# A change to a kernel

A Trainium2 kernel in raw Bass. Each change is traced through the code before it is run; then its result is given, and at the end why.

## The inputs

The reference program's inputs, by name, type and shape:

~~~text
L0_attn_a_hidden_states: float32 [2, 1024, 256]
L0_attn_a_Wq: float32 [256, 256]
L0_attn_a_bq: float32 [256]
L0_attn_a_Wk: float32 [256, 256]
L0_attn_a_bk: float32 [256]
L0_attn_a_Wv: float32 [256, 256]
L0_attn_a_bv: float32 [256]
L0_attn_a_Wo: float32 [256, 256]
L0_attn_a_bo: float32 [256]
L0_attn_b_wq: float32 [256, 256]
L0_attn_b_wk: float32 [256, 64]
L0_attn_b_wv: float32 [256, 64]
L0_attn_b_wo: float32 [256, 256]
L0_ffn_w_gate: float32 [256, 1024]
L0_ffn_w_up: float32 [256, 1024]
L0_ffn_w_down: float32 [1024, 256]
~~~

## The kernel

This version passes the check below. Parts that the changes do not touch are left out, as marked.

~~~python
from contextlib import ExitStack
import concourse.bass as bass
from concourse import mybir
F32 = mybir.dt.float32
BF16 = mybir.dt.bfloat16
ALU = mybir.AluOpType
ACT = mybir.ActivationFunctionType
AX = mybir.AxisListType
P = 128
BATCH, SEQ, D = 2, 1024, 256
TOKENS = BATCH * SEQ
TILES = TOKENS // P
BT = SEQ // P
DK = D // P
HEADS, HD = 32, 8
KV_HEADS = 8
WINDOW = 128
MASK = -10000000000.0
SCALE = 1.0 / float(HD) ** 0.5
EPS = 1e-5
INNER = 1024
BANK = 512
HALF = SEQ // BANK
GH = 4
GPB = HEADS // GH
GROUPS = BATCH * GPB
PARTS = 3
BLOCKS = 6
RUNS = ((0, 3), (3, 2), (5, 1))
ROWS = HD * BLOCKS
PAR = 64
UNITS = HALF * BT
CHUNKS = GH * BT
CPH = CHUNKS // HALF
LAG = 2
PRING = 4
CH = TOKENS // BANK
CT = BANK // P
BAND_AT = 7 * P
AREA = 23552
TWO_ONES = (1.0019378662109375, -1.0058441162109375)
VW = 32
def masked_blocks(unit):
    qh, kt = divmod(unit, BT)
    return [(kind, kt + kind - qh * (BANK // P)) for kind in (0, 1)
            if kt + kind < BT and (kt + kind) // (BANK // P) == qh]
def chunk_of(c):
    qh, r = divmod(c, CPH)
    head, qt = divmod(r, BT // HALF)
    return qh, head, qt
SLOTS = GH * UNITS + HALF
S_BANKS = (0, 1, 7)
def slot_of(u, head, ahead=True):
    return 1 + GH * u + head + (u > LAG) + (u > BT + LAG and ahead)
def turn_slot(g, qh):
    if qh:
        return GH * (LAG + 1) + 1
    return 0 if isinstance(g, int) and g == 0 else GH * (BT + LAG + 1) + 2 - SLOTS
MASKED_UNITS = [u for u in range(UNITS) if masked_blocks(u)]
MPG = len(MASKED_UNITS)
def hybrid_kernel(nc, x_in, wq_a, bq_a, wk_a, bk_a, wv_a, bv_a, wo_a, bo_a,
                  wq_b, wk_b, wv_b, wo_b, w_gate, w_up, w_down, out):
    ctx = ExitStack()
    with ctx:
        def sb(name, shape, dt=F32):
            return ctx.enter_context(nc.sbuf_tensor(name, shape, dt))
        def sem(name):
            return ctx.enter_context(nc.semaphore(name))
        def dram(name, shape, dt):
            return nc.dram_tensor(name, shape, dt, kind="Internal").ap()
# ... lines 71 to 98 left out
        vsb = sb("vsb", [P, GROUPS, BT, GH * HD])
        mneg = sb("mneg", [P, HALF, CPH])
        mres1 = sb("mres1", [P, HALF, CPH])
        mres2 = sb("mres2", [P, HALF, CPH])
        nought = sb("nought", [P, HALF, CPH])
        mparts = sb("mparts", [P, HALF, 2, PARTS, CPH // 2], BF16)
        k_max_b = sb("k_max_b", [P, 2, BANK], BF16)
        mT = sb("mT", [CPH * PARTS, HALF, P], BF16)
        sums = sb("sums", [P, BATCH, 2 * P])
        isums = sb("isums", [P, BATCH, 2 * P])
        area = sb("area", [P, AREA])
        def carve(at, shape, dt):
            n = 1
            for size in shape:
                n *= size
            end = at + n * (4 if dt == F32 else 2) // 4
            assert end <= AREA, end
            v = area[:, at:end]
            if dt != F32:
                v = v.bitcast(dt)
            names = "abcd"[:len(shape)]
            return v.rearrange("p (" + " ".join(names) + ") -> p " + " ".join(names),
                               **dict(zip(names, shape))), end
        probs, at = carve(0, [PRING, GH, BANK], F32)
        ctx_sb, at = carve(at, [HALF, BANK], F32)
        k_max, at = carve(at, [2, GH, BANK], BF16)
        k_st_at = at
# ... lines 126 to 159 left out
        def xn_of(k, c):
            return xn_b if k == 2 and c >= 2 else xn
        psum = ctx.enter_context(nc.psum_tensor("psum", [P, 8, BANK], F32))
        PV_BANK = 6
# ... lines 164 to 168 left out
        stacks_stored = [sem(f"stacks_stored{i}") for i in range(10)]
        max_loaded = [sem(f"max_stack_loaded{i}") for i in range(2)]
        st_loaded = [sem(f"stack_loaded{i}") for i in range(2)]
        mrow_stored = sem("mrow_stored")
        mrow_loaded = sem("mrow_loaded")
        ctx_stored = sem("ctx_stored")
        sums_loaded = sem("sums_loaded")
        inv_stored = sem("inv_stored")
        ctx_loaded = [sem(f"ctx_loaded{i}") for i in range(2)]
        out_stored = sem("out_stored")
        const_ready = sem("const_ready")
        const_step, ones_set, vaug_set = sem("const_step"), sem("ones_set"), sem("vaug_set")
        ln_stats, ln_mv, ln_sd, ln_rstd, ln_xn = (sem(s) for s in ("ln_stats", "ln_mv", "ln_sd", "ln_rstd", "ln_xn"))
        ln_tr, ln_evac = sem("ln_tr"), sem("ln_evac")
        proj_ready, hi_done, rest_done, mid_done, lo_done = (
            sem(s) for s in ("proj_ready", "hi_done", "rest_done", "mid_done", "lo_done"))
        v_ready, v_done = sem("v_ready"), sem("v_done")
        vaug_ready = sem("vaug_ready")
        max_ready, max_used = sem("max_ready"), sem("max_used")
        split_done, mparts_ready = sem("split_done"), sem("mparts_ready")
        mT_ready, slot_used = sem("mT_ready"), sem("slot_used")
        st_ready, masked, pv_done, ctx_copied = (
            sem(s) for s in ("st_ready", "masked", "pv_done", "ctx_copied"))
        isums_ready, ctxn_ready, o_ready = sem("isums_ready"), sem("ctxn_ready"), sem("o_ready")
        mask_started, max_started = sem("mask_started"), sem("max_started")
        x_biased, x_attended, x_fed = sem("x_biased"), sem("x_attended"), sem("x_fed")
        gate_ready, up_ready, silu_done, hid_done, mag_done, wins_done, tally_done, tally2_done, sparse_done, down_ready = (
            sem(s) for s in ("gate_ready", "up_ready", "silu_done", "hid_done", "mag_done", "wins_done",
                             "tally_done", "tally2_done", "sparse_done", "down_ready"))
        QUARTERS = [
            [(0, 0, P), (1, 0, P), (0, 1, P), (1, 1, P)],
            [(0, 0, P), (1, 0, KV_HEADS * HD), (0, 1, P)],
        ]
        PCH = [2 * len(q) for q in QUARTERS]
        PBASE = [0, BATCH * PCH[0]]
        VCH = [BT // 2, 1]
        VBASE = [0, BATCH * VCH[0]]
        V_BANKS = [[(4, 5), (6, 7)], [(4, 4), (7, 7)]]
        ORDER = [[(0, 0), (1, 0), (0, 1), (1, 1), (2, 0), (3, 0), (2, 1), (3, 1)],
                 [(0, 0), (1, 0), (2, 0), (0, 1), (1, 1), (2, 1)]]
        def proj_bank(a, b, i):
            if a == 1 and b == 0:
                return 6 + i % 2
            if a == 1:
                return (0, 1, 2, 0, 1, 0)[i]
            return i % 2 if b else i % 4
        def turned_banks(k, c):
            if k == 2 and c == 3:
                return (0, 1)
            return (2, 3) if (k == 2 and c == 2) or (k % 2 and c == 0) else (6, 7)
        O_BANKS = [(2, 3), (4, 5), (6, 7), (6, 7)]
        SD = 16 * len(RUNS)
        NQ = [len(q) for q in QUARTERS]
        QBASE = [0, BATCH * NQ[0]]
        w_a = [[wqkvo[0], wqkvo[1], wqkvo[2], wqkvo[3]], [wqo_b[0], wkv_b[0], wkv_b[1], wqo_b[1]]]
        STACK_DMAS = 64
        V_CHUNKS = [(9, 11, 13, 15), (CPH + 9,)]
        P_CHUNKS = [range(0, CPH, 2), range(CPH + 2, CPH + 8, 2)]
        P_FIRST = [0, HALF + 1]
        def in_feed(a, g, c):
            return a == 1 and isinstance(g, int) and g == 0 and c < CPH
        def max_bank(a, g, c):
            return 6 if in_feed(a, g, c) else 2 + 2 * (c % 2)
        def turn_bank(a, g, qh):
            return 6 if in_feed(a, g, CPH * qh) else S_BANKS[turn_slot(g, qh) % len(S_BANKS)]
        SLOT = [0, 1, 2, 3, 0, 1, 2, 3] + [4, 5, 9, 6, 7, 8]
        def stored(slot, pairs):
            return SD * SLOT[:pairs].count(slot)
        def loads(G, buf):
            return STACK_DMAS // 2 * (G - buf) + STACK_DMAS
        block = ctx.enter_context(nc.Block())
        @block.sync
        def _(sp):
            def load_x(c):
                b, half = divmod(c, HALF)
                sp.dma_start(x[:, c * CT:(c + 1) * CT, :],
                             x_in[b, half * BANK:(half + 1) * BANK].rearrange("(t p) d -> p t d", p=P)
                             ).then_inc(x_loaded[c], 16)
            load_x(0)
            load_x(1)
            for w, src in zip(wqkvo, (wq_a, wk_a)):
                sp.dma_start(w[:], src.rearrange("(k p) n -> p k n", p=P)).then_inc(w_loaded[0], 16)
            load_x(2)
            load_x(3)
            for w, src in zip(wqkvo[2:], (wv_a, wo_a)):
                sp.dma_start(w[:], src.rearrange("(k p) n -> p k n", p=P)).then_inc(w_loaded[0], 16)
            for i, src in enumerate((bq_a, bk_a)):
                sp.dma_start(bqk[:, i, :], src.rearrange("(m p) -> p m", p=P),
                             allow_slow_non_contiguous=True).then_inc(bias_loaded, 16)
            for dst, src in ((bv_rows, bv_a), (bo_rows, bo_a)):
                sp.dma_start(dst[:], src.rearrange("(o d) -> o d", o=1).to_broadcast((P, D))).then_inc(bias_loaded, 16)
            for w, src in zip((*wqo_b, *wkv_b), (wq_b, wo_b, wk_b, wv_b)):
# ... lines 261 to 265 left out
            def store_rows(a, b, j, lo, hi, done):
# ... lines 267 to 269 left out
                for q_part, (blk, many) in enumerate(RUNS):
                    if w == 0:
                        src = parts[SLOT[n]][lo:hi, q_part:q_part + 1, :].to_broadcast((hi - lo, many, SEQ))
                    else:
                        src = parts[SLOT[n]][lo:hi, 0:many, :]
                    to = slice(blk, blk + many)
                    if a == 1 and w == 1:
                        dst = k_stacks_b[b * GPB:(b + 1) * GPB, :, to, :].rearrange("g d k t -> (g d) k t")
                    else:
                        stacks = ((q_stacks, k_stacks), (q_stacks_b, None))[a][w]
                        dst = stacks[g0 + lo // (GH * HD):g0 + hi // (GH * HD), :, :, to, :].rearrange(
                            "g h d k t -> (g h d) k t")
                    sp.dma_start(dst, src).then_inc(done, 16)
            def split_whole(a, b, j):
                sp.wait_ge(lo_done, PBASE[a] + b * PCH[a] + ORDER[a].index((j, 1)) + 1)
# ... lines 285 to 299 left out
            def store_first_stacks():
                for j in range(2):
                    split_whole(0, 0, j)
                    store_rows(0, 0, j, 0, GH * HD, lead_stored)
                sp.wait_ge(lead_stored, 2 * SD)
                load_max_stack(0, 0, 0)
                for j in range(2):
                    store_rows(0, 0, j, GH * HD, P, stacks_stored[SLOT[j]])
                for j in range(2):
                    sp.wait_ge(stacks_stored[SLOT[j]], SD)
                load_max_stack(0, 1, 1)
            def load_max_rows(a, g, buf):
                for row_half in range(2):
                    lo = PAR * row_half
                    qs = (q_stacks, q_stacks_b)[a]
                    sp.dma_start(q_max[lo:lo + ROWS, buf, :, :],
                                 qs[g].rearrange("a d k t -> (d k) a t")).then_inc(max_loaded[buf], 16)
                    keys = slice(row_half * BANK, (row_half + 1) * BANK)
                    if a == 0:
                        sp.dma_start(k_max[lo:lo + ROWS, buf, :, :],
                                     k_stacks[g, :, :, :, keys].rearrange(
                                         "a d k t -> (d k) a t")).then_inc(max_loaded[buf], 16)
                    else:
                        sp.dma_start(k_max_b[lo:lo + ROWS, buf, :],
                                     k_stacks_b[g, :, :, keys].rearrange("d k t -> (d k) t")
                                     ).then_inc(max_loaded[buf], 16)
            def load_st_rows(a, g, buf):
                for par in range(2):
                    lo = PAR * par
                    qs = (q_stacks, q_stacks_b)[a]
                    sp.dma_start(q_st[lo:lo + ROWS, buf, :, :],
                                 qs[g, par::2].rearrange("a d k t -> (d k) a t")).then_inc(st_loaded[buf], 16)
                    if a == 0:
                        sp.dma_start(k_st[lo:lo + ROWS, buf, :, :],
                                     k_stacks[g, par::2].rearrange("a d k t -> (d k) a t")).then_inc(st_loaded[buf], 16)
                    else:
                        sp.dma_start(k_st[lo:lo + ROWS, buf, 0, :],
                                     k_stacks_b[g].rearrange("d k t -> (d k) t")).then_inc(st_loaded[buf], 16)
            def load_max_stack(a, g, buf):
                if not isinstance(g, int) or g >= 2 or a:
                    sp.wait_ge(max_ready, CHUNKS * (GROUPS * a + g - 1))
                load_max_rows(a, g, buf)
            def load_st_stack(a, g, buf):
                if not isinstance(g, int) or g >= 2 or a:
                    sp.wait_ge(st_ready, GH * UNITS * (GROUPS * a + g - 1))
                load_st_rows(a, g, buf)
            def move_max(a, g, buf, qh):
                n = HALF * (GROUPS * a + g) + qh
                sp.wait_ge(slot_used, SLOTS * (GROUPS * a + g) + turn_slot(g, qh) + 1)
                if not isinstance(g, int) or n >= 4:
                    sp.wait_ge(mrow_loaded, 32 * (n - 3))
                sp.dma_start(max_rows[buf, qh].rearrange("a c (i t) -> (a c i) t", t=P),
                             mT[:, qh, :]).then_inc(mrow_stored, 16)
                sp.wait_ge(mrow_stored, 16 * (n + 1))
                for par in range(2):
                    lo = PAR * par + ROWS
                    sp.dma_start(q_st[lo:lo + PARTS, buf, :, qh * BANK:(qh + 1) * BANK],
                                 max_rows[buf, qh, par].rearrange("c (i t) -> c i t", i=GH // 2)
                                 ).then_inc(mrow_loaded, 16)
            def store_ctx(a, g, qh):
                sp.wait_ge(ctx_copied, HALF * (GROUPS * a + g) + qh + 1)
                sp.dma_start(ctx_rows[a][g, :, :, qh * BANK:(qh + 1) * BANK], ctx_sb[:, qh, :]).then_inc(ctx_stored, 16)
            def group(a, g, buf, first=False, ahead=2):
                if ahead >= 1:
                    load_st_stack(a, g + 1, 1 - buf)
                if ahead >= 2:
                    load_max_stack(a, g + 2, buf)
                if not first:
                    store_ctx(a, g - 1, 1)
                move_max(a, g, buf, 1)
                store_ctx(a, g, 0)
                if ahead >= 1:
                    move_max(a, g + 1, 1 - buf, 0)
            def stored_all(a, batches):
                n = QBASE[a] + batches * NQ[a]
                for i in sorted(set(SLOT[QBASE[a]:n])):
                    sp.wait_ge(stacks_stored[i], stored(i, n))
            def store_inverses(a, b):
                sp.dma_start(sums[:, b, :],
                             ctx_rows[a][b * GPB:(b + 1) * GPB, :, HD, :].rearrange(
                                 "g i (s c) -> g i s c", c=2 * P)).then_inc(sums_loaded, 16)
                sp.wait_ge(isums_ready, BATCH * a + b + 1)
                sp.dma_start(inv_rows[a][b].rearrange("h (s c) -> h s c", c=2 * P),
                             isums[:, b, :]).then_inc(inv_stored, 16)
                sp.wait_ge(inv_stored, 16 * (BATCH * a + b + 1))
# ... lines 385 to 399 left out
            for a in range(2):
# ... lines 401 to 412 left out
                stored_all(a, BATCH)
                group(a, 0, 0, first=True)
                with sp.Fori(0, GPB // 2) as i:
                    group(a, 2 * i + 1, 1)
                    group(a, 2 * i + 2, 0)
                sp.wait_ge(ctx_stored, 16 * (HALF * (GROUPS * a + GPB) + 1))
                store_inverses(a, 0)
                with sp.Fori(GPB // 2, (GROUPS - 4) // 2) as i:
                    group(a, 2 * i + 1, 1)
                    group(a, 2 * i + 2, 0)
                group(a, GROUPS - 3, 1)
                group(a, GROUPS - 2, 0, ahead=1)
                sp.wait_ge(max_ready, CHUNKS * GROUPS * (a + 1))
                load_ctx(a, 0)
                group(a, GROUPS - 1, 1, ahead=0)
                store_ctx(a, GROUPS - 1, 1)
                sp.wait_ge(ctx_stored, 16 * HALF * GROUPS * (a + 1))
                store_inverses(a, 1)
                load_ctx(a, 1)
# ... lines 432 to 438 left out
        def _(pe):
# ... lines 440 to 456 left out
            def project_half(a, b, i):
# ... lines 458 to 465 left out
                else:
                    behind = 4 if a == 0 and b == 0 else 2
                    if n >= behind:
                        pe.wait_ge(rest_done, n - behind + 1)
                for k in range(DK):
                    mm = pe.matmul(psum[0:rows, proj_bank(a, b, i), :], w_a[a][w][:, k, m * P:m * P + rows],
                                   xnT[:, k, b * SEQ + half * BANK:b * SEQ + (half + 1) * BANK],
                                   start=(k == 0), stop=(k == DK - 1))
                mm.then_inc(proj_ready, 1)
            def project_v(a, b, v):
# ... lines 476 to 482 left out
                for t in range(per):
                    tok = b * SEQ + (v * per + t) * P
                    for k in range(DK):
                        mm = pe.matmul(psum[:, V_BANKS[a][b][v % 2], t * width:(t + 1) * width], xnT[:, k, tok:tok + P],
                                       w_a[a][2][:, k, :], start=(k == 0), stop=(k == DK - 1))
                mm.then_inc(v_ready, 1)
            def max_scores(a, g, buf, c):
                qh, head, qt = chunk_of(c)
                tile, n = qh * (BT // HALF) + qt, CHUNKS * (GROUPS * a + g) + c
                if c == 0:
                    pe.wait_ge(max_loaded[buf], loads(GROUPS * a + g, buf))
                    if in_feed(a, g, c):
                        pe.wait_ge(rest_done, PBASE[1] + PCH[1])
                if not isinstance(g, int) or n >= 2:
                    pe.wait_ge(max_used, n if in_feed(a, g, c) else n - 1)
                for half in (1, 0):
                    lo = PAR * half
                    mm = pe.matmul(psum[:, max_bank(a, g, c) + half, :],
                                   q_max[lo:lo + ROWS, buf, head, tile * P:(tile + 1) * P],
                                   k_max_b[lo:lo + ROWS, buf, :] if a else k_max[lo:lo + ROWS, buf, head, :],
                                   start=True, stop=True)
                mm.then_inc(max_ready, 1)
            def turn_max(a, g, qh):
                n = HALF * (GROUPS * a + g) + qh
                pe.wait_ge(mparts_ready, n + 1)
                slot = SLOTS * (GROUPS * a + g) + turn_slot(g, qh)
                if slot >= len(S_BANKS):
                    pe.wait_ge(slot_used, slot - len(S_BANKS) + 1)
                bank = psum[:, turn_bank(a, g, qh), :].bitcast(BF16)
                pe.transpose(bank[0:CPH * PARTS, 0:P], mparts[:, qh].rearrange("p a c i -> p (a c i)"),
                             ident_bf[:]).then_inc(mT_ready, 1)
            def scores(a, g, buf, u, head, ahead):
# ... lines 515 to 517 left out
                    pe.wait_ge(st_loaded[buf], loads(GROUPS * a + g, buf))
                if head == 0 and kt == 0:
                    pe.wait_ge(mrow_loaded, 32 * (HALF * (GROUPS * a + g) + qh + 1))
                if slot >= len(S_BANKS):
                    pe.wait_ge(slot_used, slot - len(S_BANKS) + 1)
                lo = PAR * (head % 2)
                pe.matmul(psum[:, S_BANKS[slot % len(S_BANKS)], :],
                          k_st[lo:lo + ROWS + PARTS, buf, 0 if a else head // 2, kt * P:(kt + 1) * P],
                          q_st[lo:lo + ROWS + PARTS, buf, head // 2, qh * BANK:(qh + 1) * BANK],
                          start=True, stop=True).then_inc(st_ready, 1)
            def times_v(a, g, buf, u, part, ahead):
                qh, kt = divmod(u, BT)
                if part == 0:
                    if a == 1 and u in MASKED_UNITS:
                        pe.wait_ge(masked, MPG * g + MASKED_UNITS.index(u) + 1)
                    else:
                        pe.wait_ge(slot_used, SLOTS * (GROUPS * a + g) + slot_of(u, GH - 1, ahead) + 1)
                    if u == 0:
                        pe.wait_ge(vaug_ready, GROUPS * a + g + 1)
                    if kt == 0 and HALF * (GROUPS * a + g) + qh:
                        pe.wait_ge(ctx_copied, HALF * (GROUPS * a + g) + qh)
                cols = slice(part * BANK // 2, (part + 1) * BANK // 2)
                for head in range(GH):
                    mm = pe.matmul(psum[head * VW:(head + 1) * VW, PV_BANK, cols], vaug[:, buf, kt, head, :],
                                   probs[:, u % PRING, head, cols], start=(kt == 0 and part == 0),
                                   stop=(kt == BT - 1), skip_group_check=True)
                if part == 1:
                    mm.then_inc(pv_done, 1)
            def group(a, g, buf, first=False, ahead=True):
                for u in range(UNITS):
                    if u == LAG + 1:
                        turn_max(a, g, 1)
                    if u == BT + LAG + 1 and ahead:
                        turn_max(a, g + 1, 0)
                    if not ahead and BT <= u < BT + CT:
                        project_tile(a, u - BT)
                    v = (u - LAG) % UNITS
                    of = (a, g, buf, v) if u >= LAG else (a, g - 1, 1 - buf, v)
                    for step in range(2):
                        scores(a, g, buf, u, 2 * step, ahead)
                        if ahead:
                            max_scores(a, g + 1, 1 - buf, 2 * u + step)
                        if u < LAG and first:
                            scores(a, g, buf, u, 2 * step + 1, ahead)
                        elif v % BT:
                            scores(a, g, buf, u, 2 * step + 1, ahead)
                            times_v(*of, step, ahead or u < LAG)
                        else:
                            if step:
                                times_v(*of, 0, ahead or u < LAG)
                                times_v(*of, 1, ahead or u < LAG)
                            scores(a, g, buf, u, 2 * step + 1, ahead)
            def project_tile(a, tile):
# ... lines 571 to 576 left out
                for m in range(DK):
                    mm = pe.matmul(psum[:, O_BANKS[c][pair], t % 2 * D:(t % 2 + 1) * D],
                                   ctxn[:, c % 2, m, t * P:(t + 1) * P], w_a[a][3][:, m, :],
                                   start=(m == 0), stop=(m == DK - 1))
                if t % 2:
                    mm.then_inc(o_ready, 1)
            def project_out(a, c):
                for t in range(4):
                    project_tile(a, 4 * c + t)
            def gate_up(f, c, h, leading=()):
                pe.wait_ge(ln_evac, 2 * (4 * (2 * f + 1) + c) + 2)
                for r in range(4):
                    n = 32 * f + 8 * c + 4 * h + r
                    cols = slice(h * 4 * P + r, (h + 1) * 4 * P, 4)
                    for w, base, done in ((wg, 0, gate_ready), (wu, 2, up_ready)):
                        if n >= 2:
                            pe.wait_ge(hid_done, n - 1)
                        for k in range(DK):
                            mm = pe.matmul(psum[:, base + r % 2, :], w[:, k, cols],
                                           xnT[:, k, c * BANK:(c + 1) * BANK], start=(k == 0), stop=(k == DK - 1))
                        mm.then_inc(done, 1)
                    if leading:
                        max_scores(1, 0, 0, leading[r])
            def down(f, c, first=0, last=INNER // P - 1, leading=()):
                half = INNER // P // 2
                pe.wait_ge(sparse_done, 8 * f + 2 * c + last // half + 1)
                if f == 0 and c == 2 and first == 0:
                    pe.wait_ge(v_done, VBASE[1] + VCH[1])
                for pair in range(2):
                    if c and first == 0:
                        pe.wait_ge(x_fed, 8 * f + 2 * (c - 1) + pair + 1)
                    for t in range(2):
                        tok = (2 * pair + t) * P
                        to = psum[:, 4 + pair, t * D:(t + 1) * D]
                        for i in range(first, last + 1):
                            mm = pe.matmul(to, hid[:, c % 2, i, tok:tok + P], wd[:, i, :],
# ... lines 613 to 660 left out
            for a in range(2):
# ... lines 662 to 666 left out
                gate_up(a, 0, 0)
                pe.wait_ge(ctx_copied, HALF * GROUPS * (a + 1))
                norm_transpose(2 * a + 1, 1)
                gate_up(a, 0, 1)
# ... lines 671 to 679 left out
                if a == 0:
# ... lines 681 to 694 left out
                    for i in range(3):
                        project_half(1, 1, i)
                    down(a, 3, first=INNER // P // 2, leading=range(12, 16))
                else:
                    down(a, 1)
                    gate_up(a, 2, 1)
# ... lines 701 to 703 left out
                    down(a, 3, last=INNER // P // 2 - 1)
                    down(a, 3, first=INNER // P // 2)
        @block.scalar
        def _(act):
            def norm(k, c):
                n, lo = 4 * k + c, c % 2 * CT
                act.wait_ge(ln_mv, n + 1)
                if n == 0:
                    act.wait_ge(const_ready, 1)
                act.activation(std[:, lo:lo + CT], mv[:, lo:lo + CT, 1], ACT.Sqrt, bias=eps[:]).then_inc(ln_sd, 1)
            def copy_transposed(k, c):
                n = 4 * k + c
                for tp in range(2):
                    act.wait_ge(ln_tr, 2 * n + tp + 1)
                    act.copy(xnT[:, :, (c * CT + 2 * tp) * P:(c * CT + 2 * tp + 2) * P].rearrange(
                        "p d (t c) -> p d t c", t=2),
                        psum[:, turned_banks(k, c)[tp], :].rearrange("p (t d c) -> p d t c", t=2, d=DK)
                    ).then_inc(ln_evac, 1)
            def split_step(a, b, i):
                if i < PCH[a]:
                    j, half = ORDER[a][i]
                    w, m, rows = QUARTERS[a][j]
                    n, s = PBASE[a] + b * PCH[a] + i, QBASE[a] + b * NQ[a] + j
                    if SLOT[s] in SLOT[:s] and half == 0:
                        act.wait_ge(stacks_stored[SLOT[s]], stored(SLOT[s], s))
                        act.wait_ge(lead_stored, 2 * SD)
                    if a == 1 and b == 0 and i == 0:
                        act.wait_ge(ctxn_ready, 4)
                    if a == 1 and b == 1 and i == 0:
                        act.wait_ge(wins_done, 3 * 8)
                    if a == 1 and b == 1 and j == 2 and half == 0:
                        for old in (4, 5):
                            act.wait_ge(stacks_stored[old], stored(old, s))
                    act.wait_ge(proj_ready, n + 1)
                    dst = parts[SLOT[s]][0:rows, 0, half * BANK:(half + 1) * BANK]
                    if a == 0:
                        act.activation(dst, psum[0:rows, proj_bank(a, b, i), :], ACT.Identity,
                                       bias=bqk[:, w, m:m + 1]).then_inc(hi_done, 1)
                    else:
                        act.copy(dst, psum[0:rows, proj_bank(a, b, i), :]).then_inc(hi_done, 1)
                if i:
                    j, half = ORDER[a][i - 1]
                    w, m, rows = QUARTERS[a][j]
                    n, s = PBASE[a] + b * PCH[a] + i - 1, QBASE[a] + b * NQ[a] + j
                    act.wait_ge(rest_done, n + 1)
                    act.copy(parts[SLOT[s]][0:rows, 1, half * BANK:(half + 1) * BANK],
                             resid[a][0:rows, n % 2, :]).then_inc(mid_done, 1)
            def exps(a, g, u, ahead):
                G = GROUPS * a + g
                if not isinstance(g, int) or UNITS * G + u >= PRING:
                    act.wait_ge(pv_done, UNITS * G + u - PRING + 1)
                for head in range(GH):
                    act.wait_ge(st_ready, GH * (UNITS * G + u) + head + 1)
                    act.activation(probs[:, u % PRING, head, :],
                                   psum[:, S_BANKS[slot_of(u, head, ahead) % len(S_BANKS)], :], ACT.Exp,
                                   scale=SCALE).then_inc(slot_used, 1)
            def copy_turned(a, g, qh):
                n = HALF * (GROUPS * a + g) + qh
                act.wait_ge(mT_ready, n + 1)
                if not isinstance(g, int) or n >= 2:
                    act.wait_ge(mrow_stored, 16 * (n - 1))
                bank = psum[:, turn_bank(a, g, qh), :].bitcast(BF16)
                act.copy(mT[:, qh, :], bank[0:CPH * PARTS, 0:P]).then_inc(slot_used, 1)
            def copy_ctx(a, g, qh):
                n = HALF * (GROUPS * a + g) + qh
                act.wait_ge(pv_done, UNITS * (GROUPS * a + g) + (qh + 1) * BT)
                if not isinstance(g, int) or n >= 2:
                    act.wait_ge(ctx_stored, 16 * (n - 1))
                act.copy(ctx_sb[:, qh, :], psum[:, PV_BANK, :]).then_inc(ctx_copied, 1)
            def group(a, g, first=False, ahead=True):
                for u in range(UNITS):
                    if u == LAG and not first:
                        copy_ctx(a, g - 1, 1)
                    if u == BT + LAG:
                        copy_ctx(a, g, 0)
                    if u == LAG + 1:
                        copy_turned(a, g, 1)
                    if u == BT + LAG + 1 and ahead:
                        copy_turned(a, g + 1, 0)
                    if first and a == 1 and u == BT:
                        stacks_out(a)
                    exps(a, g, u, ahead)
            def silu_and_size(f, c, h):
                if c == 0 and h == 0:
                    act.wait_ge(ctx_stored, 16 * HALF * GROUPS * (f + 1))
                for r in range(5):
                    n = 32 * f + 8 * c + 4 * h + r
                    if r < 4:
                        act.wait_ge(gate_ready, n + 1)
                        if n >= 2:
                            act.wait_ge(hid_done, n - 1)
                        act.activation(gated[:, r % 2, :], psum[:, r % 2, :], ACT.Silu).then_inc(silu_done, 1)
                    if r:
                        act.wait_ge(hid_done, n)
# ... lines 798 to 801 left out
            def stacks_out(a):
                n = QBASE[a] + BATCH * NQ[a]
                for i in sorted(set(SLOT[n - NQ[a]:n])):
                    act.wait_ge(stacks_stored[i], stored(i, n))
            def attend(a):
                if a == 0:
                    stacks_out(a)
                    copy_turned(a, 0, 0)
                group(a, 0, first=True)
                with act.Fori(0, (GROUPS - 2) // 2) as i:
                    group(a, 2 * i + 1)
                    group(a, 2 * i + 2)
                group(a, GROUPS - 1, ahead=False)
                norm(2 * a + 1, 0)
                copy_ctx(a, GROUPS - 1, 1)
            norm(0, 0)
            copy_transposed(0, 0)
# ... lines 819 to 871 left out
        def _(dve):
# ... lines 873 to 889 left out
            def scale(k, c):
                n, lo = 4 * k + c, c % 2 * CT
                dve.wait_ge(ln_sd, n + 1)
                if k == 2 and c == 2:
                    dve.wait_ge(stacks_stored[9], SD)
                dve.reciprocal(rstd[:, lo:lo + CT], std[:, lo:lo + CT]).then_inc(ln_rstd, 1)
                dve.wait_ge(ln_rstd, n + 1)
                for t in range(CT):
                    if n >= 2 and t % 2 == 0:
                        dve.wait_ge(ln_tr, 2 * (n - 2) + t // 2 + 1)
                    dve.tensor_scalar(xn_of(k, c)[:, lo + t, :], x[:, c * CT + t, :], mv[:, lo + t, 0:1],
                                      rstd[:, lo + t:lo + t + 1], ALU.subtract, ALU.mult).then_inc(ln_xn, 1)
            def norm(k, c):
                measure(k, c)
                scale(k, c)
            def copy_v(a, b, v):
                dve.wait_ge(v_ready, VBASE[a] + b * VCH[a] + v + 1)
                bank = psum[:, V_BANKS[a][b][v % 2], :]
                if a == 0:
                    dve.tensor_tensor(
                        vsb[:, b * GPB:(b + 1) * GPB, 2 * v:2 * v + 2, :].rearrange("p g k c -> p k g c"),
                        bank.rearrange("p (k g c) -> p k g c", k=2, g=GPB),
                        bv_rows[:].rearrange("p (o g c) -> p o g c", o=1, g=GPB).to_broadcast((P, 2, GPB, GH * HD)),
                        ALU.add).then_inc(v_done, 1)
                else:
                    dve.tensor_copy(
                        vsb[:, b * GPB:(b + 1) * GPB, :, 0:HD].rearrange("p g k c -> p k g c"),
                        bank.rearrange("p (k g c) -> p k g c", k=BT, g=GPB)).then_inc(v_done, 1)
            def split_step(a, b, i):
                if i < PCH[a]:
                    j, half = ORDER[a][i]
                    w, m, rows = QUARTERS[a][j]
                    n, s = PBASE[a] + b * PCH[a] + i, QBASE[a] + b * NQ[a] + j
                    dve.wait_ge(hi_done, n + 1)
                    hi = parts[SLOT[s]][0:rows, 0, half * BANK:(half + 1) * BANK]
                    if n >= 2:
                        dve.wait_ge(lo_done, n - 1)
                    if a == 0:
                        dve.scalar_tensor_tensor(out=resid[a][0:rows, n % 2, :], in0=psum[0:rows, proj_bank(a, b, i), :],
                                                 scalar=bqk[:, w, m:m + 1], in1=hi, op0=ALU.add,
                                                 op1=ALU.subtract).then_inc(rest_done, 1)
                    else:
                        dve.tensor_tensor(resid[a][0:rows, n % 2, :], psum[0:rows, proj_bank(a, b, i), :], hi,
                                          ALU.subtract).then_inc(rest_done, 1)
                if i:
                    j, half = ORDER[a][i - 1]
                    w, m, rows = QUARTERS[a][j]
                    n, s = PBASE[a] + b * PCH[a] + i - 1, QBASE[a] + b * NQ[a] + j
                    dve.wait_ge(mid_done, n + 1)
                    dve.tensor_tensor(parts[SLOT[s]][0:rows, 2, half * BANK:(half + 1) * BANK],
                                      resid[a][0:rows, n % 2, :],
                                      parts[SLOT[s]][0:rows, 1, half * BANK:(half + 1) * BANK],
                                      ALU.subtract).then_inc(lo_done, 1)
            def maxima(a, g, c):
                qh, head, qt = chunk_of(c)
                r = c % CPH
                G = GROUPS * a + g
                col = (head % 2) * (CPH // 2) + (head // 2) * (BT // HALF) + qt
                if r == 0 and (not isinstance(g, int) or G >= 1):
                    dve.wait_ge(mparts_ready, HALF * (G - 1) + qh + 1)
                dve.wait_ge(max_ready, CHUNKS * G + c + 1)
                bank = max_bank(a, g, c)
                slot = psum[:, bank:bank + 2, :].rearrange("p b c -> p (b c)")
                if a == 0:
                    dve.tensor_reduce(mneg[:, qh, col:col + 1], slot, AX.X, ALU.max, negate=True).then_inc(max_used, 1)
                else:
                    if not isinstance(g, int) or c >= 2 or g:
                        dve.wait_ge(max_used, CHUNKS * G + c - 1)
                    dve.sem_inc(max_started, 1)
                    at = BAND_AT - P * (qh * (BT // HALF) + qt)
                    dve.tensor_tensor_reduce(band_out[:, c % 2, :], slot, band[:, at:at + SEQ], 1.0, -3.0e38,
                                             ALU.add, ALU.max, mneg[:, qh, col:col + 1]).then_inc(max_used, 1)
            def group(a, g):
                for c in range(CHUNKS):
                    maxima(a, g + 1, c)
            def invert_sums(a, b):
                dve.wait_ge(sums_loaded, 16 * (BATCH * a + b + 1))
                dve.reciprocal(isums[:, b, :], sums[:, b, :]).then_inc(isums_ready, 1)
            def divide_ctx(a, c):
                dve.wait_ge(ctx_loaded[c % 2], 64 * (2 * a + c // 2 + 1))
                dve.tensor_tensor(ctxn[:, c % 2], ctxn[:, c % 2], inv[:, c % 2], ALU.mult).then_inc(ctxn_ready, 1)
            def add_attention(a, c):
                for pair in range(2):
                    n = 2 * c + pair
                    dve.wait_ge(o_ready, 8 * a + n + 1)
                    xs = x[:, 2 * n:2 * n + 2, :].rearrange("p t d -> p (t d)")
                    dve.tensor_tensor(xs, psum[:, O_BANKS[c][pair], :], xs, ALU.add).then_inc(x_attended, 1)
            def gated_product(f, c, h, r):
                n = 4 * (8 * f + 2 * c + h) + r
                if c >= 2 and h == 0 and r == 0:
                    dve.wait_ge(down_ready, 8 * f + 2 * (c - 1))
                dve.wait_ge(up_ready, n + 1)
                dve.wait_ge(silu_done, n + 1)
                dve.tensor_tensor(hid[:, c % 2, 4 * h + r, :], psum[:, 2 + r % 2, :], gated[:, r % 2, :],
                                  ALU.mult).then_inc(hid_done, 1)
            def hidden(f, c, h, follower=None, begun=0, leading=(), between=(), splits=(), scaled=()):
# ... lines 986 to 1030 left out
                for i in splits[2:]:
                    split_step(1, 0, i)
            def add_down(f, c, leading=()):
                for pair in range(2):
                    if leading:
                        maxima(1, 0, leading[2 * pair])
                    dve.wait_ge(down_ready, 8 * f + 2 * c + pair + 1)
                    xs = x[:, 4 * c + 2 * pair:4 * c + 2 * pair + 2, :]
                    dve.tensor_tensor(xs, psum[:, 4 + pair, :].rearrange("p (t d) -> p t d", t=2), xs,
                                      ALU.add).then_inc(x_fed, 1)
                    if leading:
                        maxima(1, 0, leading[2 * pair + 1])
            def attend(a):
                for c in range(CPH * a, CHUNKS):
                    maxima(a, 0, c)
                    if a == 1 and c == CPH:
                        scale(2, 3)
                    if c in P_CHUNKS[a] or c - 2 in P_CHUNKS[a]:
                        split_step(a, 1, P_FIRST[a] + (c - P_CHUNKS[a][0]) // 2)
                    if c - 1 in V_CHUNKS[a]:
                        copy_v(a, 1, V_CHUNKS[a].index(c - 1))
                group(a, 0)
                with dve.Fori(0, GPB // 2) as i:
                    group(a, 2 * i + 1)
                    group(a, 2 * i + 2)
                invert_sums(a, 0)
                with dve.Fori(GPB // 2, (GROUPS - 2) // 2) as i:
                    group(a, 2 * i + 1)
                    group(a, 2 * i + 2)
                divide_ctx(a, 0)
                divide_ctx(a, 1)
            norm(0, 0)
            norm(0, 1)
            norm(0, 2)
            dve.wait_ge(bias_loaded, 64)
            for i in range(4):
                split_step(0, 0, i)
            norm(0, 3)
            for i in range(4, PCH[0] + 1):
                split_step(0, 0, i)
            for v in range(VCH[0]):
                copy_v(0, 0, v)
            for a in range(2):
                attend(a)
                if a == 0:
                    dve.wait_ge(x_biased, 1)
                add_attention(a, 0)
                norm(2 * a + 1, 0)
                add_attention(a, 1)
                norm(2 * a + 1, 1)
                invert_sums(a, 1)
                hidden(a, 0, 0, follower=(0, 1))
                divide_ctx(a, 2)
# ... lines 1084 to 1098 left out
                if a == 0:
# ... lines 1100 to 1113 left out
                    measure(2, 3)
                else:
                    hidden(a, 2, 1, follower=(3, 0))
                    hidden(a, 3, 0, begun=2, follower=(3, 1))
# ... lines 1118 to 1121 left out
        def _(pool):
# ... lines 1123 to 1130 left out
            def extend_v(a, g, buf):
                G = GROUPS * a + g
                if not isinstance(g, int) or g >= 2:
                    pool.wait_ge(pv_done, UNITS * (G - 1))
                if isinstance(g, int) and g < 2:
                    pool.wait_ge(v_done, VBASE[a] + (g + 1) * VCH[a])
# ... lines 1137 to 1143 left out
            def split_max(a, g, qh):
                G = GROUPS * a + g
                n = HALF * G + qh
                pool.wait_ge(max_used, CHUNKS * G + CPH * (qh + 1))
                if not isinstance(g, int) or n >= 2:
                    pool.wait_ge(mT_ready, n - 1)
                def view(t):
                    return t[:, qh, :].rearrange("p (a i) -> p a i", a=2)
# ... lines 1152 to 1163 left out
            def mask_probs(a, g, u, ahead):
                pool.wait_ge(slot_used, SLOTS * (GROUPS * a + g) + slot_of(u, GH - 1, ahead) + 1)
                pool.sem_inc(mask_started, 1)
                for kind, tile in masked_blocks(u):
                    v = probs[:, u % PRING, :, tile * P:(tile + 1) * P]
                    if kind == 0:
                        ins = pool.affine_select(out=v, in_=v, compare_op=ALU.is_ge, fill=0.0, base=0,
                                                 pattern=[[0, GH], [-1, P]], channel_multiplier=1)
                    else:
                        ins = pool.affine_select(out=v, in_=v, compare_op=ALU.is_gt, fill=0.0, base=0,
                                                 pattern=[[0, GH], [1, P]], channel_multiplier=-1)
                ins.then_inc(masked, 1)
            def group(a, g, buf, ahead=True):
                for u in range(UNITS):
                    if u == 0:
                        split_max(a, g, 1)
                    if u == BT and ahead:
                        split_max(a, g + 1, 0)
                    if a == 1 and u in MASKED_UNITS:
                        mask_probs(a, g, u, ahead)
                    if u == 6 and ahead:
                        extend_v(a, g + 1, 1 - buf)
            def make_band():
                pool.memset(band[:], MASK).then_inc(const_step, 1)
                pool.wait_ge(const_step, 2)
                pool.affine_select(out=band[:], in_=band[:], compare_op=ALU.is_ge, fill=0.0, base=WINDOW - BAND_AT,
                                   pattern=[[1, 15 * P]], channel_multiplier=-1).then_inc(const_step, 1)
                pool.wait_ge(const_step, 3)
                pool.affine_select(out=band[:], in_=band[:], compare_op=ALU.is_gt, fill=0.0, base=BAND_AT,
                                   pattern=[[-1, 15 * P]], channel_multiplier=1).then_inc(const_step, 1)
# ... lines 1194 to 1215 left out
_INS = ["L0_attn_a_hidden_states", "L0_attn_a_Wq", "L0_attn_a_bq", "L0_attn_a_Wk", "L0_attn_a_bk", "L0_attn_a_Wv",
        "L0_attn_a_bv", "L0_attn_a_Wo", "L0_attn_a_bo", "L0_attn_b_wq", "L0_attn_b_wk", "L0_attn_b_wv",
        "L0_attn_b_wo", "L0_ffn_w_gate", "L0_ffn_w_up", "L0_ffn_w_down"]
_OUTS = [((2, 1024, 256), "float32")]
def kernel(**inputs):
# ... lines 1221 to 1226 left out
    for name in _INS:
        a = _np.ascontiguousarray(inputs[name])
        arrays[f"in_{name}_dram"] = a
        args.append(nc.dram_tensor(f"in_{name}_dram", a.shape, _mybir.dt.from_np(a.dtype), kind="ExternalInput").ap())
    for i, (shape, dtype) in enumerate(_OUTS):
        dt = _mybir.dt.from_np(_np.dtype(dtype))
        args.append(nc.dram_tensor(f"out_{i}_dram", shape, dt, kind="ExternalOutput").ap())
# ... lines 1234 to 1237 left out
~~~

## The check

Each version is built for the chip and then run in the instruction-level simulator with its race detector on. The run must end, and the outputs must be finite and agree with the reference within bounds. A version can fail by a data race, a semaphore race, a deadlock, NaN or inf, wrong values, a read of memory that it has not written, or a refusal by the build. The simulator fills memory that was never written with NaN and refuses most reads of bytes that still belong to an earlier tile.

## Change 1, to the kernel above

~~~diff
--- before.py
+++ after.py
@@ -40,6 +40,7 @@
 AREA = 23552
 TWO_ONES = (1.0019378662109375, -1.0058441162109375)
 VW = 32
+RIGHT_AT = 2 * LAG
 def masked_blocks(unit):
     qh, kt = divmod(unit, BT)
     return [(kind, kt + kind - qh * (BANK // P)) for kind in (0, 1)
@@ -187,8 +188,8 @@
         max_ready, max_used = sem("max_ready"), sem("max_used")
         split_done, mparts_ready = sem("split_done"), sem("mparts_ready")
         mT_ready, slot_used = sem("mT_ready"), sem("slot_used")
-        st_ready, masked, pv_done, ctx_copied = (
-            sem(s) for s in ("st_ready", "masked", "pv_done", "ctx_copied"))
+        st_ready, masked, pv_done, ctx_copied, ctx_right = (
+            sem(s) for s in ("st_ready", "masked", "pv_done", "ctx_copied", "ctx_right"))
         isums_ready, ctxn_ready, o_ready = sem("isums_ready"), sem("ctxn_ready"), sem("o_ready")
         mask_started, max_started = sem("mask_started"), sem("max_started")
         x_biased, x_attended, x_fed = sem("x_biased"), sem("x_attended"), sem("x_fed")
@@ -236,6 +237,8 @@
             return SD * SLOT[:pairs].count(slot)
         def loads(G, buf):
             return STACK_DMAS // 2 * (G - buf) + STACK_DMAS
+        def divided(a, g, qh):
+            return a == 1 and not (isinstance(g, int) and g == GROUPS - 1 and qh == 1)
         block = ctx.enter_context(nc.Block())
         @block.sync
         def _(sp):
@@ -358,6 +361,8 @@
                                  ).then_inc(mrow_loaded, 16)
             def store_ctx(a, g, qh):
                 sp.wait_ge(ctx_copied, HALF * (GROUPS * a + g) + qh + 1)
+                if divided(a, g, qh):
+                    sp.wait_ge(ctx_right, HALF * g + qh + 1)
                 sp.dma_start(ctx_rows[a][g, :, :, qh * BANK:(qh + 1) * BANK], ctx_sb[:, qh, :]).then_inc(ctx_stored, 16)
             def group(a, g, buf, first=False, ahead=2):
                 if ahead >= 1:
@@ -536,6 +541,8 @@
                         pe.wait_ge(vaug_ready, GROUPS * a + g + 1)
                     if kt == 0 and HALF * (GROUPS * a + g) + qh:
                         pe.wait_ge(ctx_copied, HALF * (GROUPS * a + g) + qh)
+                        if a == 1 and HALF * g + qh:
+                            pe.wait_ge(ctx_right, HALF * g + qh)
                 cols = slice(part * BANK // 2, (part + 1) * BANK // 2)
                 for head in range(GH):
                     mm = pe.matmul(psum[head * VW:(head + 1) * VW, PV_BANK, cols], vaug[:, buf, kt, head, :],
@@ -769,7 +776,8 @@
                 act.wait_ge(pv_done, UNITS * (GROUPS * a + g) + (qh + 1) * BT)
                 if not isinstance(g, int) or n >= 2:
                     act.wait_ge(ctx_stored, 16 * (n - 1))
-                act.copy(ctx_sb[:, qh, :], psum[:, PV_BANK, :]).then_inc(ctx_copied, 1)
+                cols = slice(0, BANK // 2 if divided(a, g, qh) else BANK)
+                act.copy(ctx_sb[:, qh, cols], psum[:, PV_BANK, cols]).then_inc(ctx_copied, 1)
             def group(a, g, first=False, ahead=True):
                 for u in range(UNITS):
                     if u == LAG and not first:
@@ -959,8 +967,18 @@
                     at = BAND_AT - P * (qh * (BT // HALF) + qt)
                     dve.tensor_tensor_reduce(band_out[:, c % 2, :], slot, band[:, at:at + SEQ], 1.0, -3.0e38,
                                              ALU.add, ALU.max, mneg[:, qh, col:col + 1]).then_inc(max_used, 1)
-            def group(a, g):
+            def copy_right(a, g, qh):
+                n = HALF * (GROUPS * a + g) + qh
+                dve.wait_ge(pv_done, UNITS * (GROUPS * a + g) + (qh + 1) * BT)
+                dve.wait_ge(ctx_stored, 16 * (n - 1))
+                cols = slice(BANK // 2, BANK)
+                dve.tensor_copy(ctx_sb[:, qh, cols], psum[:, PV_BANK, cols]).then_inc(ctx_right, 1)
+            def group(a, g, first=False):
                 for c in range(CHUNKS):
+                    if a == 1 and not first and c == RIGHT_AT:
+                        copy_right(a, g - 1, 1)
+                    if a == 1 and c == CPH + RIGHT_AT:
+                        copy_right(a, g, 0)
                     maxima(a, g + 1, c)
             def invert_sums(a, b):
                 dve.wait_ge(sums_loaded, 16 * (BATCH * a + b + 1))
@@ -1049,7 +1067,7 @@
                         split_step(a, 1, P_FIRST[a] + (c - P_CHUNKS[a][0]) // 2)
                     if c - 1 in V_CHUNKS[a]:
                         copy_v(a, 1, V_CHUNKS[a].index(c - 1))
-                group(a, 0)
+                group(a, 0, first=True)
                 with dve.Fori(0, GPB // 2) as i:
                     group(a, 2 * i + 1)
                     group(a, 2 * i + 2)
@@ -1057,8 +1075,12 @@
                 with dve.Fori(GPB // 2, (GROUPS - 2) // 2) as i:
                     group(a, 2 * i + 1)
                     group(a, 2 * i + 2)
+                if a == 1:
+                    copy_right(a, GROUPS - 2, 1)
                 divide_ctx(a, 0)
                 divide_ctx(a, 1)
+                if a == 1:
+                    copy_right(a, GROUPS - 1, 0)
             norm(0, 0)
             norm(0, 1)
             norm(0, 2)
~~~

### Trace

1. The diff, hunk by hunk.
- `RIGHT_AT = 2 * LAG` = 4, a chunk index for the DVE loop.
- New semaphore `ctx_right`.
- `divided(a, g, qh)`: true for a == 1, except the static g = 15, qh = 1.
- SP `store_ctx`: extra wait `ctx_right >= HALF*g + qh + 1` before the DMA out of `ctx_sb[:, qh, :]`.
- PE `times_v`: extra wait `ctx_right >= HALF*g + qh` before the first matmul into `PV_BANK` (6).
- ACT `copy_ctx`: copies columns 0:256 of bank 6 when divided, else 0:512.
- DVE `copy_right`: waits `pv_done`, `ctx_stored`, copies columns 256:512 of bank 6 into `ctx_sb[:, qh, 256:512]`, increments `ctx_right`; called in `group` at c = 4 and c = 20.
- DVE `attend`: `group(a, 0, first=True)`.
- DVE `attend` tail: `copy_right(1, 14, 1)` before `divide_ctx(a, 0)`, `copy_right(1, 15, 0)` after `divide_ctx(a, 1)`.

2. Constants. BT = 8, HALF = 2, GPB = 8, GROUPS = 16, UNITS = 16, CHUNKS = 32, CPH = 16. For a = 1, n = 2*(16+g)+qh, from 32 to 63.

3. Does the build accept the new lines? `tensor_copy` on DVE reads one fp32 PSUM operand [128, 256] and writes fp32 SBUF (`ctx_sb` carved as F32), shapes equal. One more semaphore against the 256 on the core, of which some are reserved. Is `if a == 1 and HALF * g + qh:` a truth test on a loop register? PE's driver loop is left out. The enclosing line `if kt == 0 and HALF * (GROUPS * a + g) + qh:` evaluates an expression of the same kind two lines earlier, so the new test adds no new kind of expression. `divided` short-circuits on `isinstance(g, int)` before comparing g. No refusal follows from the printed lines.

4. Count of `ctx_right`. DVE order for a = 1: group 0 at c = 20 gives (0,0), value 1; group 1 at c = 4 gives (0,1), value 2; at c = 20 (1,0), value 3. The loops `Fori(0,4)` and `Fori(4,7)` cover groups 1..14, ending at (13,1) = 28 and (14,0) = 29. The tail adds (14,1) = 30 and (15,0) = 31. So (g,qh) yields 2g+qh+1, which is what SP waits for. PE waits for 2g+qh, the previous half: (0,1) waits 1, (7,0) waits 14, (15,1) waits 31. All reachable; (15,1) is undivided and SP skips the wait.

5. Deadlock in the steady state? `copy_right(1,g,0)` at c = 20 waits `pv_done >= 16*(16+g)+8`, i.e. units 0..7 of g. PE issues `times_v` for v = 7 at u = 9, together with `max_scores` c = 18, 19. `max_scores` c waits `max_used >= n - 1`, i.e. maxima up to c-2 = 17, done before c = 20. At u = 10, step 0 issues `max_scores` c = 20 (needs maxima 18), step 1 issues c = 21 (needs maxima 19), then `times_v` v = 8 waits `ctx_right`. DVE has finished 19 and performs the copy. No cycle. The c = 4 case is the same shifted: v = 15 of g-1 is issued at u = 1, v = 0 at u = 2 after `max_scores` 4 and 5, needing maxima 3.

6. `dve.wait_ge(ctx_stored, 16*(n-1))`: for (0,0), 496 = 31 stores, made in layer 0. In general it needs the store of half n-2. SP stores (g-1,0) at the end part of its group g-1 and (g-1,1) after `load_max_stack(a,g+2)`, which waits `max_ready` up to the end of PE group g-1's max work... its value CHUNKS*(G+1) means all chunks of group g+1's predecessor set issued in PE group g-1. That is earlier than DVE's need in group g+1. Closed.

7. Deadlock in the tail? `copy_right(1,14,1)` needs PE group 15 to reach u = 1 and the store of (13,1), which SP issues in `group(a,14)` before `load_ctx(a,0)`. `copy_right(1,15,0)` follows `divide_ctx(a,0)`, `(a,1)`, which need `ctx_loaded`; SP's `load_ctx(a,0)` comes after `max_ready >= 1024`, reached in PE group 14. The body of `load_ctx` is left out. PE's `project_tile` at u = 8..11 is partly left out; DVE reaches (15,0) without a printed dependence on PE past u = 9. No cycle shown.

8. Write-after-read on bank 6. PE's next `start=True` matmul waits both `ctx_copied` and `ctx_right`; the DMA waits both. After the layer, (15,1) is copied whole by ACT and PE waits `ctx_copied >= 64`. The layer-1 `in_feed` use of bank 6 precedes group 0. These accesses are ordered. Coverage of `ctx_sb`: 0:256 from ACT plus 256:512 from DVE, so no unwritten bytes are stored.

9. Are the two reads of bank 6 ordered against each other? ACT: `act.wait_ge(pv_done, ... (qh+1)*BT)`, `ctx_stored`, then `act.copy(..., psum[:, PV_BANK, 0:256])`. DVE: the identical two waits, then `tensor_copy(..., psum[:, PV_BANK, 256:512])`. For (0,0) both wait `pv_done >= 264` and `ctx_stored >= 496`. DVE does not wait on `ctx_copied`; ACT does not wait on `ctx_right`.

10. An indirect order? Before the copy DVE ran maxima 19, which waited `max_ready` for chunk 19, issued by PE at u = 9 step 1. PE's waits up to there cover `slot_used` from exps and `ctx_copied` of the previous half only; ACT's `copy_ctx(g,0)` sits at u = 10, after exps of u = 9, and itself needs the `pv_done` of v = 7, issued after chunk 19. So DVE cannot inherit it. Conversely ACT's preceding waits (`st_ready` for u = 9, `pv_done`, `ctx_stored` of half n-2) carry `ctx_right` of earlier halves only. Neither copy precedes the other.

11. Both accesses span all 128 partitions of bank 6, so all four quadrants coincide. The Trainium skill, "PSUM — Partial Sum Buffer", states that two engines on one bank and quadrant at once collide, a ScalarE read against a VectorE read included, whether the columns are the same or disjoint, and that guarding must go by bank and quadrant rather than address. The split into left and right columns therefore separates nothing. Both copies are released by the same `pv_done` increment, so overlap is the intended behaviour. The unordered pair exists on every schedule, first at a = 1, g = 0, qh = 0.

12. Semaphore hygiene. `ctx_right` has one incrementing engine, in order, attached to the copy itself. The `ctx_stored` threshold on DVE is the same as ACT's: at value 16*(n-1) the store of half n-1 may be in flight, an existing pattern with the same count; DVE's knowledge of it differs slightly, a possible secondary semaphore complaint.

13. Weighing. Counts, coverage and liveness hold. The certain fault is the unordered ACT and DVE reads of PSUM bank 6, met at the first divided half of layer 1; the `ctx_stored` question is only possible and arises at about the same point or later. The forecast is a PSUM bank conflict, reported as a data race.

Verdict before the run: it fails with a data race (chance of passing: 14 in 100).

### Result

The version failed with a data race.

~~~text
PsumBankConflict: PSUM bank conflict (core 0): DVE READ(psum) and the earlier Activation READ(psum) both use PSUM bank 6, partitions 0-31, and nothing orders them: the earlier instruction is Activation instruction #1287 and engine DVE is only synchronized with Activation instructions through #1283.
Prior Instruction I-16144 : ACT TensorCopy wait:S[ctx_stored]>=496 out=[dt.float32@area_set+8192:[[23552, 128], [1, 256]]] in=[dt.float32@psum_set+3072:[[4096, 128], [1, 256]]]  update:S[ctx_copied]++1
Current Instruction I-18993 : DVE TensorCopy wait:S[ctx_stored]>=496 out=[dt.float32@area_set+8448:[[23552, 128], [1, 256]]] in=[dt.float32@psum_set+3328:[[4096, 128], [1, 256]]]  update:S[ctx_right]++1
~~~

## Trying a fix

Steps 9 to 11 found it: Activation #1287 is `copy_ctx` reading bank 6, DVE's read is `copy_right`, and DVE knows Activation only through #1283. Waiting for `ctx_copied` in `copy_right` orders every such pair and inherits both waits already made by ACT.

~~~diff
--- before.py
+++ after.py
@@ -970,6 +970,5 @@
             def copy_right(a, g, qh):
                 n = HALF * (GROUPS * a + g) + qh
-                dve.wait_ge(pv_done, UNITS * (GROUPS * a + g) + (qh + 1) * BT)
-                dve.wait_ge(ctx_stored, 16 * (n - 1))
+                dve.wait_ge(ctx_copied, n + 1)
                 cols = slice(BANK // 2, BANK)
                 dve.tensor_copy(ctx_sb[:, qh, cols], psum[:, PV_BANK, cols]).then_inc(ctx_right, 1)
~~~

`ctx_copied >= n + 1` counts the left copy of the same half, whose ACT waits cover the matmuls and the old store. ACT reaches it at u = 2 or 10 without needing the waiting DVE copy, so no cycle appears in printed lines. PE's `ctx_right` wait keeps the next half behind DVE. The remaining risk is the tail, where `load_ctx` and `project_tile` are partly left out. Chance of passing: 85 in 100.

The patched version passed the check.

The pass confirms the order that the single wait adds in `copy_right`, and the partly left-out tail of `load_ctx` and `project_tile` did not block; the patched version was not run on a chip. It cures the fault and keeps the split between ACT and DVE, but gives up the overlap of a half's two copies. DVE's own `pv_done` and `ctx_stored` waits went too, covered through ACT. No other printed place needs mending.

## Why change 1 failed

The rule comes from the Trainium skill, "PSUM — Partial Sum Buffer", and the run agrees with it: two engines may not access one bank and quadrant at once, even read against read on disjoint columns. In the original kernel ACT was the only reader of each half.

By that page, copies that overlap on a chip end the run with status 1004 and mostly read wrong data, near the edge of the overlap even without the error.

The trace in hindsight. Steps 9 to 11 decided it: identical waits, no order inherited through PE, and the rule that goes by bank and quadrant. The predicted pair, a = 1, g = 0, qh = 0, is the reported one.

Steps 3, 7 and 8 rested partly on left-out lines: PE's driver loop, `load_ctx`, `project_tile` and the `in_feed` calls. The result settles step 3, since the build accepted the kernel. The patched version ran to the end with the `ctx_right` counts of step 4 unchanged; its DVE waits differ from those of steps 5 to 7. The second suspicion, step 12's `dve.wait_ge(ctx_stored, 16 * (n - 1))`, does not arise in the patched version, since the patch removes that line.

To carry over. When two of TensorE, ScalarE and VectorE use one PSUM bank, as where its evacuation is split between ScalarE and VectorE, check whether both accesses, reads or writes, fall in the same 32-partition quadrant and whether semaphores order one after the other, directly or through another engine. Disjoint columns and a shared wait on the producer do not separate them.
